# A change to a kernel

A Trainium2 kernel in raw Bass. Each change is traced through the code before it is run; then its result is given, and at the end why.

## The inputs

The reference program's inputs, by name, type and shape:

~~~text
x: float32 [4, 256, 128]
ctx_512: float32 [4, 1601, 64]
L0_attn_Wq: float32 [128, 256]
L0_attn_Wk: float32 [128, 256]
L0_attn_Wv: float32 [128, 256]
L0_attn_Wo: float32 [256, 128]
L0_xattn_Wk: float32 [128, 128]
L0_xattn_bk: float32 [128]
L0_xattn_Wq: float32 [128, 128]
L0_xattn_bq: float32 [128]
L0_xattn_Wv: float32 [128, 128]
L0_xattn_bv: float32 [128]
L0_xattn_Wck: float32 [64, 128]
L0_xattn_bck: float32 [128]
L0_xattn_Wcq: float32 [128, 128]
L0_xattn_bcq: float32 [128]
L0_xattn_Wcv: float32 [64, 128]
L0_xattn_bcv: float32 [128]
L0_xattn_Wp: float32 [128, 128]
L0_xattn_bp: float32 [128]
L0_ffn_gate_W: float32 [8, 128]
L0_ffn_W_gate: float32 [8, 512, 128]
L0_ffn_W_up: float32 [8, 512, 128]
L0_ffn_W_down: float32 [8, 128, 512]
L1_attn_w_qkv: float32 [3072, 128]
L1_attn_w_fproj: float32 [64, 32]
L1_attn_b_fproj: float32 [64]
L1_attn_w_out: float32 [128, 1024]
L1_attn_b_out: float32 [128]
L1_xattn_ln1_g: float32 [128]
L1_xattn_ln1_b: float32 [128]
L1_xattn_ln2_g: float32 [128]
L1_xattn_ln2_b: float32 [128]
L1_xattn_a1_wq: float32 [16, 128, 32]
L1_xattn_a1_wk: float32 [16, 128, 32]
L1_xattn_a1_wv: float32 [16, 128, 32]
L1_xattn_a1_li1_w: float32 [512, 128]
L1_xattn_a1_li1_b: float32 [128]
L1_xattn_a1_lnx_g: float32 [128]
L1_xattn_a1_lnx_b: float32 [128]
L1_xattn_a1_lny_g: float32 [128]
L1_xattn_a1_lny_b: float32 [128]
L1_xattn_a1_ln3_g: float32 [128]
L1_xattn_a1_ln3_b: float32 [128]
L1_xattn_a1_li2_w: float32 [128, 512]
L1_xattn_a1_li2_b: float32 [512]
L1_xattn_a1_li3_w: float32 [512, 128]
L1_xattn_a1_li3_b: float32 [128]
L1_xattn_a2_wq: float32 [16, 128, 32]
L1_xattn_a2_wk: float32 [16, 64, 32]
L1_xattn_a2_wv: float32 [16, 64, 32]
L1_xattn_a2_li1_w: float32 [512, 128]
L1_xattn_a2_li1_b: float32 [128]
L1_xattn_a2_lnx_g: float32 [128]
L1_xattn_a2_lnx_b: float32 [128]
L1_xattn_a2_lny_g: float32 [64]
L1_xattn_a2_lny_b: float32 [64]
L1_xattn_a2_ln3_g: float32 [128]
L1_xattn_a2_ln3_b: float32 [128]
L1_xattn_a2_li2_w: float32 [128, 512]
L1_xattn_a2_li2_b: float32 [512]
L1_xattn_a2_li3_w: float32 [512, 128]
L1_xattn_a2_li3_b: float32 [128]
L1_ffn_centroids: float32 [8, 128]
L1_ffn_ln_g: float32 [8, 128]
L1_ffn_ln_b: float32 [8, 128]
L1_ffn_w1: float32 [8, 512, 128]
L1_ffn_b1: float32 [8, 512]
L1_ffn_w2: float32 [8, 128, 512]
L1_ffn_b2: float32 [8, 128]
~~~

## The kernel

This version passes the check below. Parts that the changes do not touch are left out, as marked.

~~~python
from contextlib import ExitStack
import numpy as np
import concourse.bass as bass
from concourse import mybir
F32 = mybir.dt.float32
BF16 = mybir.dt.bfloat16
ALU = mybir.AluOpType
ACT = mybir.ActivationFunctionType
AX = mybir.AxisListType
P = 128
B = 4
N = 256
C = 128
CC = 64
T_CTX = 1601
KT_CTX = -(-T_CTX // P)
TAIL = T_CTX - (KT_CTX - 1) * P
NT = B * N // P
H = 16
BH = B * H
E = 8
F = 512
FB = F // P
# ... lines 24 to 26 left out
EXP_LN = "natural_log_exp_and_others"
SINK_ITERS = 20
SINK_EPS = 0.05
Q_PART = {1: (0, 0, 0, 1, 1, 2), 2: (0, 0, 1, 1, 0, 2)}
K_PART = {1: (0, 1, 2, 0, 1, 0), 2: (0, 1, 0, 1, 2, 0)}
# ... lines 32 to 34 left out
        self.base = CREDIT
    def at(self, n):
        return n + self.base
    def passed(self, n):
        self.base += n
class K:
    def __init__(self):
        self.sems = {}
def columns(widths):
    at, n = {}, 0
    for name, w in widths:
        at[name] = (n, w)
# ... lines 47 to 50 left out
WC0, WC0_N = columns([("ck", 128), ("cv", 128)])
# ... lines 52 to 55 left out
WC1, WC1_N = columns([("k", 512), ("v", 512)])
COL, COL_N = columns([("xk", 1), ("xq", 1), ("xcq", 1), ("xck", 1), ("fp", 1)]
# ... lines 58 to 64 left out
def sub(tensor, table, name, rows=P):
    a, w = table[name]
    return tensor[0:rows, a:a + w]
# ... lines 68 to 72 left out
def stage_setup(nc, k, ctx, d):
    def sb(name, shape, dt=F32):
        return ctx.enter_context(nc.sbuf_tensor(name, shape, dt))
    k.ps = ctx.enter_context(nc.psum_tensor("ps", [P, 8, 512], F32))
    k.x = sb("x", [P, NT, C])
    k.xT = sb("xT", [P, NT * P])
    k.ident = sb("ident", [P, P])
# ... lines 80 to 85 left out
    k.col = sb("col", [P, COL_N])
    k.row = sb("row", [P, ROW_N])
    k.eps = sb("eps", [P, 1])
# ... lines 89 to 97 left out
        k.sems[name] = Sem(ctx, nc, name)
    sems = k.sems
    with nc.Block() as block:
        @block.sync
        def _(sp):
            for s in sems.values():
                sp.sem_inc(s.s, CREDIT)
            sp.dma_start(k.col[:, :], d["col"]).then_inc(sems["loaded"].s, 16)
            sp.dma_start(k.row[:, :], d["row"].broadcast_to([P, ROW_N])).then_inc(sems["loaded"].s, 16)
            sp.dma_start(k.x[:, :, :], d["x"].rearrange("(t p) c -> p t c", p=P)).then_inc(sems["loaded"].s, 16)
    with nc.Block() as block:
        @block.sync
        def _(sp):
            sp.wait_ge(sems["loaded"].s, sems["loaded"].at(48))
# ... lines 112 to 136 left out
    sems["loaded"].passed(48)
    sems["filled"].passed(16)
def stage_norm(nc, k, src, dst, gain=None, shift=None):
    vec, act = k.sems["vec"], k.sems["act"]
# ... lines 141 to 166 left out
        def _(a):
            a.preload_act_table_set(EXP_LN)
            a.wait_ge(vec.s, vec.at(2))
            a.activation(k.ln_lg[:, :], k.ln_mv[:, :, 1], ACT.Ln, bias=k.eps[:, 0:1]).then_inc(act.s, 1)
            a.wait_ge(act.s, act.at(1))
            a.activation(k.ln_rs[:, :], k.ln_lg[:, :], ACT.Exp, scale=-0.5).then_inc(act.s, 1)
# ... lines 173 to 175 left out
    mm, read = k.sems["mm"], k.sems["read"]
    with nc.Block() as block:
        @block.tensor
        def _(pe):
            for t in range(NT):
                ins = pe.transpose(k.ps[:, t // 4, (t % 4) * P:(t % 4 + 1) * P], src[:, t, :], k.ident[:, :])
                if t % 4 == 3:
                    ins.then_inc(mm.s, 1)
# ... lines 184 to 195 left out
def stage_load(nc, k, moves):
    loaded = k.sems["loaded"]
    with nc.Block() as block:
        @block.sync
        def _(sp):
            for dst, src in moves:
                sp.dma_start(dst, src).then_inc(loaded.s, 16)
            sp.wait_ge(loaded.s, loaded.at(16 * len(moves)))
    loaded.passed(16 * len(moves))
class Scratch:
    def __init__(self, nc, name, D, T, which, exact=False, thin=False):
        self.D, self.T = D, T
# ... lines 208 to 212 left out
        shape = (3, BH * D, T) if thin else (self.passes, BH * D, self.spp, T)
        self.ap = nc.dram_tensor(name, shape, F32 if exact else BF16, kind="Internal").ap()
        part = (Q_PART if which == "q" else K_PART)[self.passes]
        self.part = part
# ... lines 217 to 228 left out
        self.stores = 1 if thin else len(self.moves)
        self.loads = 6 if thin else self.passes
    def store(self, sp, sem, row0, tile, col0, width):
        if self.thin:
            sp.dma_start(self.ap[:, bass.ds(row0, P), col0:col0 + width].rearrange("a r t -> r a t"),
                         tile[:, :, :]).then_inc(sem.s, 16)
            return
        for ps, slot, n, part, rep in self.moves:
            i = tile[:, part:part + 1, :].broadcast_to([P, n, width]) if rep else tile[:, part:part + n, :]
            sp.dma_start(self.ap[ps, bass.ds(row0, P), slot:slot + n, col0:col0 + width], i).then_inc(sem.s, 16)
    def load(self, sp, sem, dst, s, G):
        D, R = self.D, self.R
# ... lines 241 to 247 left out
        for ps in range(self.passes):
# ... lines 249 to 252 left out
        self.D, self.T = D, T
        self.DP = max(D, 32)
# ... lines 255 to 257 left out
    def store(self, sp, sem, b, t0, n, tile):
        sp.dma_start(self.ap[bass.ds(b * self.NB, self.NB), t0:t0 + n, :].rearrange("k t c -> t k c"),
                     tile[0:n, :].rearrange("p (k c) -> p k c", c=P)).then_inc(sem.s, 16)
RING = 4
LAG = 2
def stage_project(nc, k, name, heads, values):
    mm, read, act, vec, pool = (k.sems[n] for n in ("mm", "read", "act", "vec", "pool"))
    wrote = [k.sems["wrote%d" % n] for n in range(RING)]
    vwrote = [k.sems["vwrote%d" % n] for n in range(RING)]
    units = [(item, c) for item in heads for c in range(2)]
    U = len(units)
    NV = NT if values else 0
    stored = [0] * RING
    before = []
# ... lines 272 to 275 left out
        vsrc, vw, vbias, vals = values
        D, DP = vals.D, vals.DP
    with ExitStack() as ctx:
        full = ctx.enter_context(nc.sbuf_tensor(name + "_full", [P, RING, 512], F32))
        rest = ctx.enter_context(nc.sbuf_tensor(name + "_rest", [P, RING, 512], F32))
        part = ctx.enter_context(nc.sbuf_tensor(name + "_part", [P, RING, 3, 512], BF16))
# ... lines 282 to 286 left out
                    def _(v):
                        v.memset(vt[:, :, :], 1.0)
# ... lines 289 to 336 left out
            def _(g):
                for u in range(U):
                    g.wait_ge(vec.s, vec.at(firsts(u)))
                    g.tensor_tensor(rest[:, u % RING, :], full[:, u % RING, :], part[:, u % RING, 0, :],
                                    ALU.subtract).then_inc(pool.s, 1)
# ... lines 342 to 362 left out
def firsts(u):
    return 0 if u < 0 else u + 1 + max(0, u - LAG)
def seconds(u, total):
    return min(u + LAG + 1, total) + u + 1
def stage_attention(nc, k, name, T, scale, mask, qs, ks, vals, out):
# ... lines 368 to 370 left out
    passes, R, G, DP = qs.passes, qs.R, vals.G, vals.DP
# ... lines 372 to 374 left out
    ident = k.ident if fp32 else k.identb
# ... lines 376 to 391 left out
    PIECES = 2 if NSL == 2 else 4
    (scores, scores_read, negmax, shift_t, shift_in, st_ready, exp_done, probs_used, out_read,
     masked, vec, filled, divided, inverted) = (k.sems[n] for n in (
         "scores", "scores_read", "negmax", "shift_t", "shift_in", "st_ready", "exp_done", "probs_used",
         "out_read", "masked", "vec", "filled", "divided", "inverted"))
# ... lines 397 to 402 left out
    with ExitStack() as ctx:
        def sb(n, shape, dtype=F32):
            return ctx.enter_context(nc.sbuf_tensor(name + "_" + n, shape, dtype))
# ... lines 406 to 424 left out
        with nc.Block() as block:
# ... lines 426 to 663 left out
            def _(g_):
# ... lines 665 to 686 left out
                def both(s, buf, more=True):
# ... lines 688 to 695 left out
    for s_, n_ in [(scores, NS * NSL + 3 * folded), (scores_read, NS * NSL + 3 * folded), (negmax, NS),
                   (shift_t, NS), (shift_in, NS), (st_ready, NS * NG), (exp_done, NS * NG),
                   (probs_used, NS * NG), (out_read, NS), (divided, NS), (inverted, NS),
                   (masked, NS * NG if mask == "after" else 0), (vec, VI * NS), (filled, NF)] \
            + [(o, NS // NBUF * 16 * NDMA) for o in ops] + [(o, NS // 2 * 16 * NVD) for o in arrived]:
        s_.passed(n_)
def stage_output(nc, k, terms, w, bias):
    mm2, vec = k.sems["mm2"], k.sems["vec"]
    nb = w.shape[1] // C
    with nc.Block() as block:
        @block.gpsimd
        def _(g):
            if bias is not None:
                g.tensor_tensor(k.x[:, :, :], k.x[:, :, :], bias.unsqueeze(1).broadcast_to([P, NT, C]),
                                ALU.add).then_inc(k.sems["pool"].s, 1)
        @block.tensor
        def _(pe):
            for t in range(NT):
                todo = [(o, j) for o in terms for j in range(nb)]
                for n, (o, j) in enumerate(todo):
                    c0 = ((t // 2) * nb + j) * N + (t % 2) * P
# ... lines 717 to 721 left out
        def _(v):
            if bias is not None:
                v.wait_ge(k.sems["pool"].s, k.sems["pool"].at(1))
            for half in range(2):
                v.wait_ge(mm2.s, mm2.at(half + 1))
                xs = k.x[:, half * 4:half * 4 + 4, :].rearrange("p t c -> p (t c)")
                v.tensor_tensor(xs, k.ps[:, half, :], xs, ALU.add).then_inc(vec.s, 1)
# ... lines 729 to 732 left out
def stage_project_rotary(nc, k, w1, wf, qs, ks, values):
    mm, read, vec, pool, act = (k.sems[n] for n in ("mm", "read", "vec", "pool", "act"))
    wrote = (k.sems["wrote0"], k.sems["wrote1"])
    D = 64
    units = [(which, j, c) for which in "qk" for j in range(8) for c in range(2)]
    vunits = [(t, half) for t in range(NT) for half in range(2)]
    vwrote = [k.sems["vwrote%d" % n] for n in range(RING)]
    with ExitStack() as ctx:
        vt = ctx.enter_context(nc.sbuf_tensor("rot_vt", [P, RING, H * D], F32))
        fenc = ctx.enter_context(nc.sbuf_tensor("fenc", [P, N], F32))
        turned = ctx.enter_context(nc.sbuf_tensor("turned", [P, 2, 2, 512], F32))
        full = ctx.enter_context(nc.sbuf_tensor("rot_full", [P, 2, 512], F32))
        with nc.Block() as block:
            @block.tensor
            def _(pe):
                pe.matmul(k.ps[:, 7, 0:N], sub(wf, WF, "fp", 32), sub(wf, WF, "fourier", 32),
                          start=True, stop=True).then_inc(mm.s, 1)
            @block.scalar
            def _(a):
                a.wait_ge(mm.s, mm.at(1))
                a.activation(fenc[:, :], k.ps[:, 7, 0:N], ACT.Identity,
                             bias=sub(k.col, COL, "fp")).then_inc(act.s, 1)
        mm.passed(1)
        act.passed(1)
        with nc.Block() as block:
# ... lines 758 to 772 left out
            def _(v):
                for u, (which, j, c) in enumerate(units):
                    v.wait_ge(mm.s, mm.at(u + 1))
                    v.wait_ge(pool.s, pool.at(2 * (u - 1)))
                    for r, table in enumerate(("cos", "sin")):
                        v.tensor_tensor(turned[:, u % 2, r, :].rearrange("p (b n) -> p b n", b=2),
                                        k.ps[:, (u % 2) * 2 + r, :].rearrange("p (b n) -> p b n", b=2),
                                        sub(w1, W1, table).unsqueeze(1).broadcast_to([P, 2, N]),
                                        ALU.mult).then_inc(vec.s, 1)
            @block.gpsimd
            def _(g):
                for u, (which, j, c) in enumerate(units):
                    g.wait_ge(vec.s, vec.at(2 * u + 2))
                    g.wait_ge(wrote[u % 2].s, wrote[u % 2].at(16 * (u // 2)))
                    g.tensor_tensor(full[:, u % 2, :], turned[:, u % 2, 0, :], turned[:, u % 2, 1, :],
                                    ALU.add).then_inc(pool.s, 1)
                    g.wait_ge(pool.s, pool.at(2 * u + 1))
                    f3 = full[:, u % 2, :].rearrange("p (b n) -> p b n", b=2)
                    g.tensor_tensor(f3, f3, fenc[:, :].unsqueeze(1).broadcast_to([P, 2, N]),
                                    ALU.add).then_inc(pool.s, 1)
            @block.scalar
            def _(a):
                for u, (t, half) in enumerate(vunits):
                    a.wait_ge(mm.s, mm.at(len(units) + u + 1))
                    a.wait_ge(vwrote[t % RING].s, vwrote[t % RING].at(16 * (t // RING)))
                    a.activation(vt[:, t % RING, half * 512:(half + 1) * 512], k.ps[:, 4 + u % 4, :],
                                 ACT.Copy).then_inc(act.s, 1)
            @block.sync
            def _(sp):
                for u, (which, j, c) in enumerate(units):
                    sp.wait_ge(pool.s, pool.at(2 * u + 2))
                    dst = (qs if which == "q" else ks).ap[0].rearrange("(b r) s t -> r b (s t)", b=B)
                    sp.dma_start(dst[j * P:(j + 1) * P, 2 * c:2 * c + 2, :],
                                 full[:, u % 2, :].rearrange("p (b n) -> p b n", b=2)).then_inc(wrote[u % 2].s, 16)
# ... lines 807 to 809 left out
                for n in range(2):
                    sp.wait_ge(wrote[n].s, wrote[n].at(16 * len(units) // 2))
                for n in range(RING):
                    sp.wait_ge(vwrote[n].s, vwrote[n].at(16 * NT // RING))
    mm.passed(len(units) + len(vunits))
    vec.passed(2 * len(units))
    pool.passed(2 * len(units))
    act.passed(len(vunits))
    for w_ in vwrote:
# ... lines 819 to 1005 stand in the diff
        @block.tensor
        def _(pe):
            for t in range(NT):
                ins = pe.matmul(k.ps[:, 0, t * E:(t + 1) * E], k.xT[:, t * P:(t + 1) * P], w, start=True, stop=True)
            ins.then_inc(mm.s, 1)
        @block.vector
        def _(v):
            v.wait_ge(mm.s, mm.at(1))
            v.tensor_scalar(dst[:, :, :].rearrange("p t e -> p (t e)"), k.ps[:, 0, 0:NT * E], scale, None,
                            ALU.mult).then_inc(vec.s, 1)
    mm.passed(1)
    vec.passed(1)
def stage_sinkhorn(nc, k, la):
    mm, vec, act = k.sems["mm"], k.sems["vec"], k.sems["act"]
    with ExitStack() as ctx:
        def sb(n, shape):
            return ctx.enter_context(nc.sbuf_tensor("sink_" + n, shape, F32))
        mr, sm, lg = sb("mr", [P, NT]), sb("sm", [P, NT]), sb("lg", [P, NT])
# ... lines 1024 to 1031 left out
        with nc.Block() as block:
            @block.vector
            def _(v):
                with v.Fori(0, SINK_ITERS) as i:
                    v.tensor_reduce(mr[:, :], la[:, :, :], AX.X, ALU.max).then_inc(vec.s, 1)
                    v.wait_ge(vec.s, i * 10 + (1 + vec.base))
                    v.tensor_tensor(la[:, :, :], la[:, :, :], over_experts(mr[:, :]), ALU.subtract).then_inc(vec.s, 1)
                    v.wait_ge(act.s, i * 4 + (1 + act.base))
                    v.tensor_reduce(sm[:, :], ex[:, :, :], AX.X, ALU.add).then_inc(vec.s, 1)
                    v.wait_ge(act.s, i * 4 + (2 + act.base))
                    v.tensor_tensor(la[:, :, :], la[:, :, :], over_experts(lg[:, :]), ALU.subtract).then_inc(vec.s, 1)
                    v.wait_ge(vec.s, i * 10 + (4 + vec.base))
                    v.tensor_reduce(mc[:, :], la_et, AX.X, ALU.max).then_inc(vec.s, 1)
                    v.wait_ge(mm.s, i * 3 + (1 + mm.base))
                    v.tensor_reduce(m8[:, :], k.ps[0:E, 0, 0:P], AX.X, ALU.max).then_inc(vec.s, 1)
# ... lines 1047 to 1084 left out
def stage_top(nc, k, name, score, weight, top, gains=None):
    vec = k.sems["vec"]
    with ExitStack() as ctx:
        def sb(n, shape):
            return ctx.enter_context(nc.sbuf_tensor(name + "_" + n, shape, F32))
# ... lines 1090 to 1092 left out
        with nc.Block() as block:
            @block.vector
            def _(v):
# ... lines 1096 to 1100 left out
                def over(a):
                    return a[:, :].unsqueeze(2).broadcast_to([P, NT, E])
# ... lines 1103 to 1120 left out
def stage_experts(nc, k, name, srcT, w_in, w_down, weight, gated):
    mm, mm2, read, act, vec = (k.sems[n] for n in ("mm", "mm2", "read", "act", "vec"))
    weights = (k.sems["weights0"], k.sems["weights1"])
    nw = 2 if gated else 1
    U = 2 * FB
    with ExitStack() as ctx:
        def sb(n, shape, dtype=F32):
            return ctx.enter_context(nc.sbuf_tensor(name + "_" + n, shape, dtype))
# ... lines 1129 to 1134 left out
        with nc.Block() as block:
# ... lines 1136 to 1173 left out
            def _(a):
                def expert(e, par):
                    for c in range(2):
                        for f in range(FB):
# ... lines 1178 to 1182 left out
                            else:
                                a.wait_ge(mm2.s, e * 2 + (c - 1 + mm2.base))
                                a.activation(hid[:, f, c * 512:(c + 1) * 512], k.ps[:, u % 2, :], ACT.Relu,
                                             bias=b1[:, par, f:f + 1]).then_inc(act.s, 1)
# ... lines 1187 to 1228 left out
def stage_expert_bias(nc, k, weight, b2):
    mm, read = k.sems["mm"], k.sems["read"]
# ... lines 1231 to 1244 left out
            def _(v):
                v.wait_ge(mm.s, mm.at(1))
                v.tensor_copy(wT[:, :], k.ps[0:E, 0:2, :].rearrange("p a b -> p (a b)")).then_inc(read.s, 1)
                v.wait_ge(mm.s, mm.at(2))
                v.tensor_tensor(k.x[:, :, :].rearrange("p t c -> p (t c)"),
                                k.ps[:, 2:4, :].rearrange("p a b -> p (a b)"),
                                k.x[:, :, :].rearrange("p t c -> p (t c)"), ALU.add).then_inc(read.s, 1)
    mm.passed(2)
    read.passed(2)
def stage_mlp(nc, k, name, srcT, w2, b2, w3, bias):
    mm, mm2, act, vec = (k.sems[n] for n in ("mm", "mm2", "act", "vec"))
    with ExitStack() as ctx:
        hid = ctx.enter_context(nc.sbuf_tensor(name + "_hid", [P, FB, NT * P], F32))
        with nc.Block() as block:
            @block.gpsimd
            def _(g):
                g.tensor_tensor(k.x[:, :, :], k.x[:, :, :], bias.unsqueeze(1).broadcast_to([P, NT, C]), ALU.add)
            @block.tensor
            def _(pe):
                for u in range(2 * FB):
                    c, f = u // FB, u % FB
                    pe.wait_ge(act.s, act.at(u - 3))
                    pe.matmul(k.ps[:, u % 4, :], w2[:, f * P:(f + 1) * P], srcT[:, c * 512:(c + 1) * 512],
                              start=True, stop=True).then_inc(mm.s, 1)
            @block.scalar
            def _(a):
                for u in range(2 * FB):
                    c, f = u // FB, u % FB
                    a.wait_ge(mm.s, mm.at(u + 1))
                    a.activation(hid[:, f, c * 512:(c + 1) * 512], k.ps[:, u % 4, :], ACT.Gelu,
                                 bias=b2[:, f:f + 1]).then_inc(act.s, 1)
        mm.passed(2 * FB)
        act.passed(2 * FB)
        with nc.Block() as block:
            @block.tensor
            def _(pe):
                for t in range(NT):
                    for f in range(FB):
                        ins = pe.matmul(k.ps[:, t // 4, (t % 4) * P:(t % 4 + 1) * P], hid[:, f, t * P:(t + 1) * P],
                                        w3[:, f * C:(f + 1) * C], start=(f == 0), stop=(f == FB - 1))
                    if t % 4 == 3:
                        ins.then_inc(mm2.s, 1)
            @block.vector
            def _(v):
                for half in range(2):
                    v.wait_ge(mm2.s, mm2.at(half + 1))
                    xs = k.x[:, half * 4:half * 4 + 4, :].rearrange("p t c -> p (t c)")
                    v.tensor_tensor(xs, k.ps[:, half, :], xs, ALU.add).then_inc(vec.s, 1)
# ... lines 1293 to 1297 left out
        def _(g):
            if b is None:
                g.tensor_copy(dst[:, :, :], a[:, :, :])
            else:
                g.tensor_tensor(dst[:, :, :], a[:, :, :], b[:, :, :], ALU.add)
def stage_sigmoid_of_best(nc, k, logits, best, weight):
    vec, act = k.sems["vec"], k.sems["act"]
    with nc.Block() as block:
        @block.vector
        def _(v):
            v.tensor_reduce(best[:, :], logits[:, :, :], AX.X, ALU.max).then_inc(vec.s, 1)
            v.wait_ge(act.s, act.at(1))
            v.tensor_scalar(best[:, :], best[:, :], 1.0, None, ALU.add).then_inc(vec.s, 1)
# ... lines 1311 to 1316 left out
        def _(a):
            a.wait_ge(vec.s, vec.at(1))
            a.activation(best[:, :], best[:, :], ACT.Exp, scale=-1.0).then_inc(act.s, 1)
    vec.passed(3)
    act.passed(1)
def decoder(nc, d, out):
    k = K()
    with ExitStack() as whole:
        def sb_in(ctx, name, shape, dtype=F32):
            return ctx.enter_context(nc.sbuf_tensor(name, shape, dtype))
        stage_setup(nc, k, whole, d)
        def col(name, j=0, rows=P):
            a, w = COL[name]
            return k.col[0:rows, a + j:a + j + 1]
        def row(name):
# ... lines 1332 to 1339 stand in the diff
                q0, k0 = Scratch(nc, "q0", 16, N, "q"), Scratch(nc, "k0", 16, N, "k")
                v0 = Values(nc, "v0", 16, N)
                heads = [(k.xT, w0[:, W0[n][0] + j * P:W0[n][0] + (j + 1) * P], None, scr, j * P)
                         for n, scr in (("wq", q0), ("wk", k0)) for j in range(2)]
                stage_project(nc, k, "p0", heads, (k.xT, sub(w0, W0, "wv"), None, v0))
                stage_attention(nc, k, "a0", N, 8 ** -0.5, "causal", q0, k0, v0, o0)
                stage_output(nc, k, [o0], sub(w0, W0, "wo"), None)
            stage_norm(nc, k, k.x, k.x)
            stage_transpose(nc, k, k.x, [(k.xT, None, None)])
            with ExitStack() as c2:
                o1 = sb_in(c2, "o1", [P, BH // 4 * N])
                oc = sb_in(c2, "oc", [P, BH // 4 * N])
                q1, k1 = Scratch(nc, "q1", 8, N, "q"), Scratch(nc, "k1", 8, N, "k")
                qc, kc = Scratch(nc, "qc", 8, N, "q", thin=True), Scratch(nc, "kc", 8, T_CTX, "k", thin=True)
                v1, vc = Values(nc, "v1", 8, N), Values(nc, "vc", 8, T_CTX)
                heads = [(k.xT, sub(w0, W0, "xq"), col("xq"), q1, 0),
# ... lines 1356 to 1363 stand in the diff
            stage_norm(nc, k, k.x, k.x)
            stage_transpose(nc, k, k.x, [(k.xT, None, None)])
            with ExitStack() as c2:
                plan = sb_in(c2, "plan", [P, NT, E])
                kept = sb_in(c2, "kept", [P, NT, E])
                weight = sb_in(c2, "weight0", [P, NT, E])
                stage_logits(nc, k, sub(w0, W0, "gate"), plan, -1.0 / SINK_EPS)
# ... lines 1371 to 1377 left out
        with ExitStack() as ctx:
            w1 = sb_in(ctx, "w1", [P, W1_N])
            wf = sb_in(ctx, "wf", [32, WF_N])
            o2 = sb_in(ctx, "o2", [P, BH // 2 * N])
            q2, k2 = Scratch(nc, "q2", 64, N, "q", True), Scratch(nc, "k2", 64, N, "k", True)
            v2 = Values(nc, "v2", 64, N)
            stage_load(nc, k, [(w1[:, :], d["w1"]), (wf[:, :], d["wf"])])
            stage_project_rotary(nc, k, w1, wf, q2, k2, v2)
            stage_attention(nc, k, "a2", N, 64 ** -0.5, None, q2, k2, v2, o2)
            stage_output(nc, k, [o2], sub(w1, W1, "o"), row("out"))
# ... lines 1388 to 1400 stand in the diff
                stage_load(nc, k, [(wx[:, :], d["w" + unit])])
                stage_norm(nc, k, k.x, k.x, row(ln + "_g"), row(ln + "_b"))
                stage_add(nc, k, keep, k.x)
                stage_norm(nc, k, k.x, z)
                with ExitStack() as c2:
                    T = N if unit == "a1" else T_CTX
                    qs, ks = (Scratch(nc, unit + which, 32, n, which, thin=(unit == "a2"))
                              for which, n in (("q", N), ("k", T)))
                    vv = Values(nc, unit + "v", 32, T)
                    oo = sb_in(c2, unit + "o", [P, BH // 4 * N])
                    outs = [(k.xT, col(unit + "lnx_g"), col(unit + "lnx_b"))]
                    if unit == "a1":
                        outs.append((yT, col(unit + "lny_g"), col(unit + "lny_b")))
                    stage_transpose(nc, k, z, outs)
                    qa, ka = WX["q"][0], WX["k"][0]
                    heads = [(k.xT, wx[:, qa + j * P:qa + (j + 1) * P], None, qs, j * P) for j in range(4)]
                    if unit == "a1":
                        heads += [(yT, wx[:, ka + j * P:ka + (j + 1) * P], None, ks, j * P) for j in range(4)]
# ... lines 1419 to 1427 stand in the diff
                stage_norm(nc, k, k.x, z)
                stage_transpose(nc, k, z, [(k.xT, col(unit + "ln3_g"), col(unit + "ln3_b"))])
                stage_mlp(nc, k, "m" + unit, k.xT, sub(wx, WX, "li2"),
                          k.col[:, COL[unit + "li2_b"][0]:COL[unit + "li2_b"][0] + FB],
                          sub(wx, WX, "li3"), row(unit + "li3"))
                stage_add(nc, k, k.x, k.x, keep)
# ... lines 1434 to 1450 left out
        with nc.Block() as block:
            @block.sync
            def _(sp):
                o = k.sems["out"]
                sp.dma_start(out.rearrange("(t p) c -> p t c", p=P), k.x[:, :, :]).then_inc(o.s, 16)
                sp.wait_ge(o.s, o.at(16))
def layout(i):
    def pack(table, total, parts, rows=P):
# ... lines 1459 to 1482 left out
    turn = np.concatenate([np.arange(1, hd, 2), np.arange(0, hd, 2)])
    ff = np.arange(N, dtype=np.float32)[:, None] * np.arange(1, 17, dtype=np.float32)
    fourier = np.concatenate([np.sin(ff), np.cos(ff)], axis=-1).T
    wq, wk, wv = i["L1_attn_w_qkv"].reshape(3, H, hd, C)
# ... lines 1487 to 1491 left out
    col = {}
# ... lines 1493 to 1511 left out
        col[n] = i["L0_xattn_b" + n[1:]][:, None]
    col["fp"] = np.tile(i["L1_attn_b_fproj"], 2)[:, None]
# ... lines 1514 to 1516 left out
    row = {"xv": "L0_xattn_bv", "xcv": "L0_xattn_bcv", "xp": "L0_xattn_bp", "out": "L1_attn_b_out",
# ... lines 1518 to 1520 left out
    rows = {n: i[v][None, :] for n, v in row.items()}
# ... lines 1522 to 1541 left out
~~~

## The check

Each version is built for the chip and then run in the instruction-level simulator with its race detector on. The run must end, and the outputs must be finite and agree with the reference within bounds. A version can fail by a data race, a semaphore race, a deadlock, NaN or inf, wrong values, a read of memory that it has not written, or a refusal by the build. The simulator fills memory that was never written with NaN and refuses most reads of bytes that still belong to an earlier tile. The race detector takes semaphore waits and drains, with what follows from them, as order. Queue order serves between TensorE's matmuls and transposes, except in the row-tile case below; on another engine it does not order a compute instruction's write after an earlier compute instruction's read, whatever the distance. It also counts as data races, when nothing orders them, two engines on one PSUM bank and 32-partition quadrant, reads included; two matmuls from different row tiles of one tiling mode into one bank and quadrant; and two Pool instructions in which different Q7 cores both read or both write the same 16 partitions, the cores being counted from each operand's start partition. A wait on an engine's compute instruction covers its earlier compute instructions. Most reads of SBUF or PSUM bytes last written under another tensor's name are refused, padding included.

## Change 1, to the kernel above

~~~diff
--- before.py
+++ after.py
@@ -819,187 +819,206 @@
         w_.passed(16 * NT // RING)
     for n in range(2):
         wrote[n].passed(16 * len(units) // 2)
-def stage_context(nc, k, name, wk, wv, kbias, vbias, scratch, vals, ctxT=None, ctx_rows=None,
-                  gain=None, shift=None):
-    norm = ctx_rows is not None
+def stage_context_rows(nc, k, name, ctx_rows, gain, shift, cT):
+    mm, read, act, vec, loaded = (k.sems[n] for n in ("mm", "read", "act", "vec", "loaded"))
+    W = KT_CTX * P
+    quads = [(b, q) for b in range(B) for q in range(4)]
+    with ExitStack() as ctx:
+        def sb(n, shape, dtype=F32):
+            return ctx.enter_context(nc.sbuf_tensor(name + "_" + n, shape, dtype))
+        rows = sb("rows", [P, B, KT_CTX, CC])
+        square = sb("square", [P, 2, KT_CTX, CC])
+        total, mean, var, lg, rs = (sb(n, [P, B, KT_CTX]) for n in ("total", "mean", "var", "lg", "rs"))
+        with nc.Block() as block:
+            @block.gpsimd
+            def _(g):
+                g.memset(rows[:, :, KT_CTX - 1, :], 0.0)
+        with nc.Block() as block:
+            @block.sync
+            def _(sp):
+                for b in range(B):
+                    src = ctx_rows[b * T_CTX:(b + 1) * T_CTX, :]
+                    sp.dma_start(rows[:, b, 0:KT_CTX - 1, :], src[0:T_CTX - TAIL, :].rearrange(
+                        "(t p) c -> p t c", p=P)).then_inc(loaded.s, 16)
+                    sp.dma_start(rows[0:TAIL, b, KT_CTX - 1, :], src[T_CTX - TAIL:T_CTX, :]).then_inc(loaded.s, 16)
+                    sp.wait_ge(loaded.s, loaded.at(32 * (b + 1)))
+            def turn(v, b, q):
+                n = 512 if q < 3 else P
+                v.wait_ge(mm.s, mm.at(4 * b + q + 1))
+                v.tensor_scalar(cT[:, b * W + q * 512:b * W + q * 512 + n], k.ps[:, 4 * (b % 2) + q, 0:n], gain, shift,
+                                ALU.mult, ALU.add).then_inc(read.s, 1)
+            @block.vector
+            def _(v):
+                def over(a, b):
+                    return a[:, b, :].unsqueeze(2).broadcast_to([P, KT_CTX, CC])
+                for b in range(B):
+                    v.wait_ge(loaded.s, loaded.at(32 * (b + 1)))
+                    v.tensor_reduce(total[:, b, :], rows[:, b, :, :], AX.X, ALU.add).then_inc(vec.s, 1)
+                    v.wait_ge(vec.s, vec.at(6 * b + 1))
+                    v.tensor_scalar(mean[:, b, :], total[:, b, :], 1.0 / CC, None, ALU.mult).then_inc(vec.s, 1)
+                    v.wait_ge(vec.s, vec.at(6 * b + 2))
+                    v.tensor_tensor(rows[:, b, :, :], rows[:, b, :, :], over(mean, b), ALU.subtract).then_inc(vec.s, 1)
+                    v.wait_ge(act.s, act.at(3 * b + 1))
+                    v.tensor_reduce(total[:, b, :], square[:, b % 2, :, :], AX.X, ALU.add).then_inc(vec.s, 1)
+                    v.wait_ge(vec.s, vec.at(6 * b + 4))
+                    v.tensor_scalar(var[:, b, :], total[:, b, :], 1.0 / CC, None, ALU.mult).then_inc(vec.s, 1)
+                    v.wait_ge(act.s, act.at(3 * b + 3))
+                    v.tensor_tensor(rows[:, b, :, :], rows[:, b, :, :], over(rs, b), ALU.mult).then_inc(vec.s, 1)
+                    if b > 0:
+                        for q in range(4):
+                            turn(v, b - 1, q)
+                for q in range(4):
+                    turn(v, B - 1, q)
+            @block.scalar
+            def _(a):
+                a.preload_act_table_set(EXP_LN)
+                for b in range(B):
+                    a.wait_ge(vec.s, vec.at(6 * b + 3))
+                    a.activation(square[:, b % 2, :, :], rows[:, b, :, :], ACT.Square).then_inc(act.s, 1)
+                    a.wait_ge(vec.s, vec.at(6 * b + 5))
+                    a.activation(lg[:, b, :], var[:, b, :], ACT.Ln, bias=k.eps[:, 0:1]).then_inc(act.s, 1)
+                    a.wait_ge(act.s, act.at(3 * b + 2))
+                    a.activation(rs[:, b, :], lg[:, b, :], ACT.Exp, scale=-0.5).then_inc(act.s, 1)
+            @block.tensor
+            def _(pe):
+                for b in range(B):
+                    pe.wait_ge(vec.s, vec.at(6 * b + 6))
+                    if b > 1:
+                        pe.wait_ge(read.s, read.at(4 * (b - 1)))
+                    for t in range(KT_CTX):
+                        ins = pe.matmul(k.ps[:, 4 * (b % 2) + t // 4, (t % 4) * P:(t % 4 + 1) * P],
+                                        rows[:, b, t, :].unsqueeze(1).broadcast_to([P, 2, CC]), k.ident[:, :],
+                                        start=True, stop=True, is_transpose=True)
+                        if t % 4 == 3 or t == KT_CTX - 1:
+                            ins.then_inc(mm.s, 1)
+        mm.passed(4 * B)
+        read.passed(4 * B)
+        act.passed(3 * B)
+        vec.passed(6 * B)
+        loaded.passed(32 * B)
+def stage_context(nc, k, name, wk, wv, kbias, vbias, scratch, vals, cT, pitch):
     D, DP = vals.D, vals.DP
     HD = H * D
     widths = [401, 400, 400, 400]
     starts = [0, 401, 801, 1201]
-    units = [(j, c) for j in range(HD // P) for c in range(4)]
-    U = len(units)
-    NTR = 4 if norm else 0
-    RD = NTR + KT_CTX
-    MM = NTR + U + KT_CTX
-    ND = 16 * scratch.stores
-    NV = 2 * U + (3 if norm else 0)
-    NA = 2 * U + (2 if norm else 0)
-    NLOAD = 32 if norm else 16
-    VN = [len(range(r, KT_CTX, RING)) * 16 for r in range(RING)]
-    mm, read, act, vec, pool, loaded = (k.sems[n] for n in ("mm", "read", "act", "vec", "pool", "loaded"))
+    KU = HD // P * 4
+    keys = [(b, j, c) for b in range(B) for j in range(HD // P) for c in range(4)]
+    tiles = [(b, t) for b in range(B) for t in range(KT_CTX)]
+    NK, NVT = len(keys), len(tiles)
+    order = []
+    for n in range(NK):
+        order.append(("k", n))
+        order += [("v", t) for t in range(n * NVT // NK, (n + 1) * NVT // NK)]
+    kmm, vmm, act, vec, pool, read = (k.sems[n] for n in ("mm", "mm2", "act", "vec", "pool", "read"))
     wrote = [k.sems["wrote%d" % n] for n in range(RING)]
     vwrote = [k.sems["vwrote%d" % n] for n in range(RING)]
-    va, vv = act.base + NA - 2 * U, vec.base + NV - 2 * U
+    ND = 16 * scratch.stores
     with ExitStack() as ctx:
         def sb(n, shape, dtype=F32):
             return ctx.enter_context(nc.sbuf_tensor(name + "_" + n, shape, dtype))
-        cT = sb("cT", [CC, KT_CTX * P if norm else T_CTX])
-        full = sb("full", [P, RING, 401])
         rest = sb("rest", [P, RING, 401])
         part = sb("part", [P, RING, 3, 401], BF16)
         vt = sb("vt", [P, RING, H * DP])
-        if norm:
-            rows = sb("rows", [P, KT_CTX, CC])
-            st = sb("st", [P, KT_CTX, 6])
-            mv = sb("mv", [P, KT_CTX, 2])
-            lg = sb("lg", [P, KT_CTX])
-            rs = sb("rs", [P, KT_CTX])
+        if DP > D:
+            with nc.Block() as block:
+                @block.vector
+                def _(v):
+                    v.memset(vt[:, :, :], 1.0)
         with nc.Block() as block:
-            @block.gpsimd
-            def _(g):
-                if norm:
-                    g.memset(rows[:, KT_CTX - 1, :], 0.0)
+            @block.tensor
+            def _(pe):
+                for what, n in order:
+                    if what == "k":
+                        b, j, c = keys[n]
+                        if n >= 4:
+                            pe.wait_ge(vec.s, vec.at(n - 3))
+                        pe.matmul(k.ps[:, n % 4, 0:widths[c]], wk[0:CC, j * P:(j + 1) * P],
+                                  cT[0:CC, b * pitch + starts[c]:b * pitch + starts[c] + widths[c]],
+                                  start=True, stop=True).then_inc(kmm.s, 1)
+                    else:
+                        b, t = tiles[n]
+                        m = P if t < KT_CTX - 1 else TAIL
+                        if n >= 4:
+                            pe.wait_ge(read.s, read.at(n - 3))
+                        pe.matmul(k.ps[0:m, 4 + n % 4, 0:HD], cT[CC:P, b * pitch + t * P:b * pitch + t * P + m], wv[CC:P, :],
+                                  start=True, stop=True).then_inc(vmm.s, 1)
+            @block.scalar
+            def _(a):
+                for n in range(NK + LAG):
+                    if n < NK:
+                        W = widths[keys[n][2]]
+                        a.wait_ge(kmm.s, kmm.at(n + 1))
+                        if n >= RING:
+                            a.wait_ge(wrote[n % RING].s, wrote[n % RING].at(n // RING * ND))
+                        o, i = part[:, n % RING, 0, 0:W], k.ps[:, n % 4, 0:W]
+                        if kbias is None:
+                            a.activation(o, i, ACT.Copy).then_inc(act.s, 1)
+                        else:
+                            a.activation(o, i, ACT.Identity, bias=kbias).then_inc(act.s, 1)
+                    if n >= LAG:
+                        m, W = n - LAG, widths[keys[n - LAG][2]]
+                        a.wait_ge(vec.s, vec.at(m + 1))
+                        a.activation(part[:, m % RING, 1, 0:W], rest[:, m % RING, 0:W], ACT.Copy).then_inc(act.s, 1)
             @block.vector
             def _(v):
-                if DP > D:
-                    v.memset(vt[:, :, :], 1.0)
-        with nc.Block() as block:
-            @block.sync
-            def _(sp):
-                with sp.Fori(0, B) as b:
-                    sp.wait_ge(mm.s, b * MM + mm.base)
-                    if norm:
-                        src = ctx_rows[bass.ds(b * T_CTX, T_CTX), :]
-                        sp.dma_start(rows[:, 0:KT_CTX - 1, :], src[0:T_CTX - TAIL, :].rearrange(
-                            "(t p) c -> p t c", p=P)).then_inc(loaded.s, 16)
-                        sp.dma_start(rows[0:TAIL, KT_CTX - 1, :], src[T_CTX - TAIL:T_CTX, :]).then_inc(loaded.s, 16)
-                    else:
-                        sp.dma_start(cT[:, :], ctxT[:, bass.ds(b * T_CTX, T_CTX)]).then_inc(loaded.s, 16)
-                    for u, (j, c) in enumerate(units):
-                        sp.wait_ge(vec.s, b * NV + (seconds(u, U) + vv))
-                        scratch.store(sp, wrote[u % RING], b * HD + j * P, part[:, u % RING, :, 0:widths[c]],
-                                      starts[c], widths[c])
-                    for t in range(KT_CTX):
-                        sp.wait_ge(read.s, b * RD + (NTR + t + 1 + read.base))
-                        vals.store(sp, vwrote[t % RING], b, t * P, P if t < KT_CTX - 1 else TAIL,
-                                   vt[:, t % RING, :])
-                for n in range(RING):
-                    sp.wait_ge(wrote[n].s, wrote[n].at(B * U // RING * ND))
-                    sp.wait_ge(vwrote[n].s, vwrote[n].at(B * VN[n]))
-            @block.tensor
-            def _(pe):
-                with pe.Fori(0, B) as b:
-                    if norm:
-                        pe.wait_ge(vec.s, b * NV + (3 + vec.base))
-                        pe.wait_ge(read.s, b * RD + read.base)
-                        pe.transpose(k.ps[:, 4, 0:P], k.x[:, 0, :], k.ident[:, :])
-                        for t in range(KT_CTX):
-                            ins = pe.transpose(k.ps[0:CC, 4 + t // 4, (t % 4) * P:(t % 4 + 1) * P],
-                                               rows[:, t, :], k.ident[:, :])
-                            if t % 4 == 3 or t == KT_CTX - 1:
-                                ins.then_inc(mm.s, 1)
-                        pe.wait_ge(read.s, b * RD + (NTR + read.base))
-                    else:
-                        pe.wait_ge(loaded.s, b * NLOAD + (NLOAD + loaded.base))
-                    for u, (j, c) in enumerate(units):
-                        pe.wait_ge(act.s, b * NA + (firsts(u - 4) + va))
-                        pe.matmul(k.ps[:, u % 4, 0:widths[c]], wk[:, j * P:(j + 1) * P],
-                                  cT[:, starts[c]:starts[c] + widths[c]], start=True, stop=True).then_inc(mm.s, 1)
-                    for t in range(KT_CTX):
-                        n = P if t < KT_CTX - 1 else TAIL
-                        pe.wait_ge(read.s, b * RD + ((NTR + t - 3 if t > 3 else NTR) + read.base))
-                        pe.matmul(k.ps[0:n, 4 + t % 4, 0:HD], cT[:, t * P:t * P + n], wv,
-                                  start=True, stop=True).then_inc(mm.s, 1)
-            @block.scalar
-            def _(a):
-                if norm:
-                    a.preload_act_table_set(EXP_LN)
-                with a.Fori(0, B) as b:
-                    if norm:
-                        a.wait_ge(vec.s, b * NV + (2 + vec.base))
-                        a.activation(lg[:, :], mv[:, :, 1], ACT.Ln, bias=k.eps[:, 0:1]).then_inc(act.s, 1)
-                        a.wait_ge(act.s, b * NA + (1 + act.base))
-                        a.activation(rs[:, :], lg[:, :], ACT.Exp, scale=-0.5).then_inc(act.s, 1)
-                    for u in range(U + LAG):
-                        if u < U:
-                            W = widths[units[u][1]]
-                            i, o = k.ps[:, u % 4, 0:W], full[:, u % RING, 0:W]
-                            a.wait_ge(mm.s, b * MM + (NTR + u + 1 + mm.base))
-                            if kbias is None:
-                                a.activation(o, i, ACT.Copy).then_inc(act.s, 1)
-                            else:
-                                a.activation(o, i, ACT.Identity, bias=kbias).then_inc(act.s, 1)
-                        if u >= LAG:
-                            w_, W = u - LAG, widths[units[u - LAG][1]]
-                            a.wait_ge(pool.s, b * U + (w_ + 1 + pool.base))
-                            a.activation(part[:, w_ % RING, 1, 0:W], rest[:, w_ % RING, 0:W],
-                                         ACT.Copy).then_inc(act.s, 1)
-            @block.vector
-            def _(v):
-                def value_tile(b, t):
-                    n = P if t < KT_CTX - 1 else TAIL
-                    v.wait_ge(mm.s, b * MM + (NTR + U + t + 1 + mm.base))
-                    r = t % RING
-                    v.wait_ge(vwrote[r].s, b * VN[r] + (16 * (t // RING) + vwrote[r].base))
-                    o = vt[0:n, r, :].rearrange("p (h d) -> p h d", d=DP)[:, :, 0:D]
-                    i = k.ps[0:n, 4 + t % 4, 0:HD].rearrange("p (h d) -> p h d", d=D)
+                for what, n in order:
+                    if what == "k":
+                        W = widths[keys[n][2]]
+                        v.wait_ge(act.s, act.at(firsts(n)))
+                        if n >= RING:
+                            v.wait_ge(pool.s, pool.at(n - RING + 1))
+                        v.scalar_tensor_tensor(out=rest[:, n % RING, 0:W], in0=k.ps[:, n % 4, 0:W],
+                                               scalar=0.0 if kbias is None else kbias,
+                                               in1=part[:, n % RING, 0, 0:W], op0=ALU.add,
+                                               op1=ALU.subtract).then_inc(vec.s, 1)
+                        continue
+                    t = tiles[n][1]
+                    m = P if t < KT_CTX - 1 else TAIL
+                    v.wait_ge(vmm.s, vmm.at(n + 1))
+                    if n >= RING:
+                        v.wait_ge(vwrote[n % RING].s, vwrote[n % RING].at(16 * (n // RING)))
+                    o = vt[0:m, n % RING, :].rearrange("p (h d) -> p h d", d=DP)[:, :, 0:D]
+                    i = k.ps[0:m, 4 + n % 4, 0:HD].rearrange("p (h d) -> p h d", d=D)
                     if vbias is None:
                         v.tensor_copy(o, i).then_inc(read.s, 1)
                     else:
-                        v.tensor_tensor(o, i, vbias[0:n, :].rearrange("p (h d) -> p h d", d=D),
+                        v.tensor_tensor(o, i, vbias[0:m, :].rearrange("p (h d) -> p h d", d=D),
                                         ALU.add).then_inc(read.s, 1)
-                with v.Fori(0, B) as b:
-                    if norm:
-                        v.wait_ge(loaded.s, b * NLOAD + (NLOAD + loaded.base))
-                        for t in range(KT_CTX):
-                            ins = v.bn_stats(st[:, t, :], rows[:, t, :])
-                        ins.then_inc(vec.s, 1)
-                        v.wait_ge(vec.s, b * NV + (1 + vec.base))
-                        v.memset(lg[:, :], 0.0)
-                        for t in range(KT_CTX):
-                            ins = v.bn_aggr(mv[:, t, :], st[:, t, :])
-                        ins.then_inc(vec.s, 1)
-                        v.wait_ge(act.s, b * NA + (2 + act.base))
-                        for t in range(KT_CTX):
-                            ins = v.tensor_scalar(rows[:, t, :], rows[:, t, :], mv[:, t, 0:1], rs[:, t:t + 1],
-                                                  ALU.subtract, ALU.mult)
-                        ins.then_inc(vec.s, 1)
-                        for q in range(NTR):
-                            n = 512 if q < 3 else P
-                            v.wait_ge(mm.s, b * MM + (q + 1 + mm.base))
-                            v.tensor_scalar(cT[:, q * 512:q * 512 + n], k.ps[0:CC, 4 + q, 0:n], gain, shift,
-                                            ALU.mult, ALU.add).then_inc(read.s, 1)
-                    for u in range(U + LAG):
-                        if u < U:
-                            W = widths[units[u][1]]
-                            v.wait_ge(act.s, b * NA + (firsts(u) + va))
-                            s_ = wrote[u % RING]
-                            v.wait_ge(s_.s, b * (U // RING * ND) + (u // RING * ND + s_.base))
-                            v.tensor_copy(part[:, u % RING, 0, 0:W], full[:, u % RING, 0:W]).then_inc(vec.s, 1)
-                        if u >= LAG:
-                            w_, W = u - LAG, widths[units[u - LAG][1]]
-                            v.wait_ge(act.s, b * NA + (seconds(w_, U) + va))
-                            v.tensor_tensor(part[:, w_ % RING, 2, 0:W], rest[:, w_ % RING, 0:W],
-                                            part[:, w_ % RING, 1, 0:W], ALU.subtract).then_inc(vec.s, 1)
-                    for t in range(KT_CTX):
-                        value_tile(b, t)
             @block.gpsimd
             def _(g):
-                with g.Fori(0, B) as b:
-                    for u, (j, c) in enumerate(units):
-                        W = widths[c]
-                        g.wait_ge(vec.s, b * NV + (firsts(u) + vv))
-                        g.tensor_tensor(rest[:, u % RING, 0:W], full[:, u % RING, 0:W], part[:, u % RING, 0, 0:W],
-                                        ALU.subtract).then_inc(pool.s, 1)
-    mm.passed(B * MM)
-    read.passed(B * RD)
-    act.passed(B * NA)
-    vec.passed(B * NV)
-    pool.passed(B * U)
-    loaded.passed(B * NLOAD)
+                for n in range(NK):
+                    W = widths[keys[n][2]]
+                    g.wait_ge(act.s, act.at(seconds(n, NK)))
+                    g.tensor_tensor(part[:, n % RING, 2, 0:W], rest[:, n % RING, 0:W], part[:, n % RING, 1, 0:W],
+                                    ALU.subtract).then_inc(pool.s, 1)
+            def put(sp, n):
+                b, j, c = keys[n]
+                sp.wait_ge(pool.s, pool.at(n + 1))
+                scratch.store(sp, wrote[n % RING], b * HD + j * P, part[:, n % RING, :, 0:widths[c]],
+                              starts[c], widths[c])
+            @block.sync
+            def _(sp):
+                for what, n in order:
+                    if what == "v":
+                        b, t = tiles[n]
+                        sp.wait_ge(read.s, read.at(n + 1))
+                        vals.store(sp, vwrote[n % RING], b, t * P, P if t < KT_CTX - 1 else TAIL, vt[:, n % RING, :])
+                    if what == "k" and n >= 2:
+                        put(sp, n - 2)
+                for n in range(NK - 2, NK):
+                    put(sp, n)
+                for n in range(RING):
+                    sp.wait_ge(wrote[n].s, wrote[n].at(NK // RING * ND))
+                    sp.wait_ge(vwrote[n].s, vwrote[n].at(NVT // RING * 16))
+    kmm.passed(NK)
+    vmm.passed(NVT)
+    act.passed(2 * NK)
+    vec.passed(NK)
+    pool.passed(NK)
+    read.passed(NVT)
     for n in range(RING):
-        wrote[n].passed(B * U // RING * ND)
-        vwrote[n].passed(B * VN[n])
+        wrote[n].passed(NK // RING * ND)
+        vwrote[n].passed(NVT // RING * 16)
 def stage_logits(nc, k, w, dst, scale):
     mm, vec = k.sems["mm"], k.sems["vec"]
     with nc.Block() as block:
@@ -1332,8 +1351,8 @@
             return sub(k.row, ROW, name)
         with ExitStack() as ctx:
             w0 = sb_in(ctx, "w0", [P, W0_N])
-            wc0 = sb_in(ctx, "wc0", [CC, WC0_N])
-            stage_load(nc, k, [(w0[:, :], d["w0"]), (wc0[:, :], d["wc0"])])
+            wc0 = sb_in(ctx, "wc0", [P, WC0_N])
+            stage_load(nc, k, [(w0[:, :], d["w0"]), (wc0[0:CC, :], d["wc0"]), (wc0[CC:P, :], d["wc0"])])
             stage_transpose(nc, k, k.x, [(k.xT, None, None)])
             with ExitStack() as c2:
                 o0 = sb_in(c2, "o0", [P, BH // 4 * N])
@@ -1356,8 +1375,11 @@
                          (k.xT, sub(w0, W0, "xk"), col("xk"), k1, 0),
                          (k.xT, sub(w0, W0, "xcq"), col("xcq"), qc, 0)]
                 stage_project(nc, k, "p1", heads, (k.xT, sub(w0, W0, "xv"), row("xv"), v1))
-                stage_context(nc, k, "c0", sub(wc0, WC0, "ck", CC), sub(wc0, WC0, "cv", CC), col("xck"),
-                              row("xcv"), kc, vc, ctxT=d["ctxT"])
+                with ExitStack() as c3:
+                    cT0 = sb_in(c3, "cT0", [P, B * T_CTX])
+                    stage_load(nc, k, [(cT0[0:CC, :], d["ctxT"]), (cT0[CC:P, :], d["ctxT"])])
+                    stage_context(nc, k, "c0", sub(wc0, WC0, "ck"), sub(wc0, WC0, "cv"), col("xck"),
+                                  row("xcv"), kc, vc, cT0, T_CTX)
                 stage_attention(nc, k, "a1", N, 8 ** -0.5, "causal", q1, k1, v1, o1)
                 stage_attention(nc, k, "ac", T_CTX, 8 ** -0.5, None, qc, kc, vc, oc)
                 stage_output(nc, k, [o1, oc], sub(w0, W0, "xp"), row("xp"))
@@ -1388,13 +1410,14 @@
         stage_norm(nc, k, k.x, k.x)
         with ExitStack() as ctx:
             wx = sb_in(ctx, "wx", [P, WX_N])
-            wc1 = sb_in(ctx, "wc1", [CC, WC1_N])
+            wc1 = sb_in(ctx, "wc1", [P, WC1_N])
             xx = sb_in(ctx, "xx", [P, NT, C])
             keep = sb_in(ctx, "keep", [P, NT, C])
             z = sb_in(ctx, "z", [P, NT, C])
             yT = sb_in(ctx, "yT", [P, NT * P])
             cent = sb_in(ctx, "cent", [P, E])
-            stage_load(nc, k, [(cent[:, :], d["cent"]), (wc1[:, :], d["wc1"])])
+            lny = COL["a2lny_g"][0]
+            stage_load(nc, k, [(k.col[CC:P, lny:lny + 2], d["col"][0:CC, lny:lny + 2]), (cent[:, :], d["cent"]), (wc1[0:CC, :], d["wc1"]), (wc1[CC:P, :], d["wc1"])])
             stage_add(nc, k, xx, k.x)
             for unit in ("a1", "a2"):
                 ln = "ln1" if unit == "a1" else "ln2"
@@ -1419,9 +1442,11 @@
                     stage_project(nc, k, "p" + unit, heads,
                                   (yT, sub(wx, WX, "v"), None, vv) if unit == "a1" else None)
                     if unit == "a2":
-                        stage_context(nc, k, "c1", sub(wc1, WC1, "k", CC), sub(wc1, WC1, "v", CC), None,
-                                      None, ks, vv, ctx_rows=d["ctx"], gain=col("a2lny_g", rows=CC),
-                                      shift=col("a2lny_b", rows=CC))
+                        with ExitStack() as c3:
+                            cT1 = sb_in(c3, "cT1", [P, B * KT_CTX * P])
+                            stage_context_rows(nc, k, "c1", d["ctx"], col("a2lny_g"), col("a2lny_b"), cT1)
+                            stage_context(nc, k, "c1", sub(wc1, WC1, "k"), sub(wc1, WC1, "v"), None,
+                                          None, ks, vv, cT1, KT_CTX * P)
                     stage_attention(nc, k, "t" + unit, T, 32 ** -0.5, "after" if unit == "a1" else None,
                                     qs, ks, vv, oo)
                     stage_output(nc, k, [oo], sub(wx, WX, "li1"), row(unit + "li1"))
~~~

### Trace

1. The hunks, in order.
 - New `stage_context_rows`: tensors `rows`, `square`, `total`, `mean`, `var`, `lg`, `rs`; PSUM banks 0-7; semaphores mm, read, act, vec, loaded; output `cT`.
 - `stage_context` rewritten: batches unrolled, keys in banks 0-3 on partitions 0:64, values in banks 4-7 on partitions 64:128; semaphores mm, mm2, act, vec, pool, read, wrote*, vwrote*. `full` is gone.
 - `wc0` and `wc1` grow to 128 rows, loaded twice.
 - `cT0` is loaded twice from `d["ctxT"]`; `cT1` comes from the rows stage.
 - `k.col[CC:P, lny:lny + 2]` is loaded from rows 0:64 of `d["col"]`.

2. Rows load. `g.memset(rows[:, :, KT_CTX - 1, :], 0.0)` has its own Block. Then each b issues two DMAs (1536 rows, then TAIL = 1601-1536 = 65) and SP waits `32 * (b + 1)` before the next pair. Could Vector's wait pass on a mixture of increments? At b=0 only two DMAs exist and 32 is their full sum; b=1 is issued after that. The count is exact. Rows 65..127 of the last tile hold zeros, so no unwritten byte is read and Ln sees eps.

3. Vector and Scalar chain, b=0: reduce vec 1, mean vec 2 (waits 1), in-place subtract vec 3 (waits 2, which also covers the reduce's read of `rows`), Square waits vec 3 and gives act 1. The second reduce waits act 1 and overwrites `total`, whose reader was vec 2, already waited. `var` waits vec 4; Ln waits vec 5; Exp waits act 2 and gives act 3; the multiply waits act 3, so Square's read is closed. For b=2, `square[:, 0]` is rewritten after vec 15, beyond vec 4 that read it. For b=3 the totals are vec 24 and act 12, which match `passed(6 * B)` and `passed(3 * B)`.

4. Transposes. PE waits `6 * b + 6`; increments come at t=3, 7, 11, 12: four per b. Banks are 4*(b%2)+t//4, so b=0 uses 0-3, b=1 uses 4-7, b=2 again 0-3 after `read.at(4)`. Turns of batch 0 run in Vector's iteration b=1, before anything depends on b=2, so there is no cycle. Does a turn read a bank that PE still writes? Turn q waits mm 4b+q+1, whose increment sits on the bank's last transpose. Bank sharing is closed.

5. The operand `rows[:, b, t, :].unsqueeze(1).broadcast_to([P, 2, CC])` is a stationary [128, 2x64] with a zero step, so M=128, and the output is the 64 transposed rows twice. The old call `pe.transpose(k.ps[0:CC, ...], rows[:, t, :], k.ident)` has the same operand order: data stationary, identity moving, as the Trainium skill's TensorE page gives `out = in.T @ identity`. The SBUF page allows later dims as element steps, and partition still comes from dim 0. Whether the builder accepts a zero step in the stationary operand is not stated there; nothing printed forbids it. All 128 PSUM rows are written before a turn reads `0:n`, n=512 or 128 for bank 3.

6. Gain and shift now need 128 rows. `lny:lny + 2` assumes `a2lny_b` follows `a2lny_g`; that COL line is left out. The load writes under `k.col` itself, in a stage with its own final wait at 16*4. No ordering fault; the adjacency stays an assumption.

7. Key path. c0: HD=128, NK=16; c1: HD=512, NK=64; NVT=52. Is `firsts(n)` right for the new Scalar order? Iteration n issues first n then second n-2: before and including first 5 there are 6 firsts and 3 seconds = 9; `firsts(5)` = 5+1+3 = 9. `seconds(5, 16)` = 8+6 = 14: iteration 7 has 8 firsts and seconds 0..5. For the last, `seconds(15,16)` = 32 = `2 * NK`. The counts hold.

8. Reuse of slots. PE key n=4 waits vec 1: Vector's subtraction 0 came after act first 0, so both bank readers are done. Scalar first 4 waits wrote[0] at 16 (thin, stores=1, ND=16), and second 0 already waited vec 1, which read `part[...,0]`. Vector n=4 waits pool 1; Pool 0 waits act seconds(0)=4, so Scalar's read of `rest` slot 0 is closed too. Pool's write of part 2 in slot 0 follows first 4, which follows the old store. Each wrote semaphore has one DMA in flight.

9. `scalar_tensor_tensor` has one PSUM input, `part` from SBUF and an immediate or [P,1] scalar; the VectorE limit of one PSUM tensor is met. It gives (psum + bias) - bf16 part. Pool touches only SBUF.

10. Values. PE tile n waits read n-3, Vector waits vwrote[n%4] at 16*(n//4). n=4 in bank 4 waits read 1. The tail is m=65 throughout; `vt` is memset in its own Block when DP > D (c0), and c1 has D=DP=32 and writes all columns. Final counts: 52/4*16 = 208, consistent.

11. Row tiles: keys are on partitions 0:64, values on 64:128, so queue order does not serve between them. Do they share a bank? Keys `n % 4`, values `4 + n % 4`: never. Completion is on separate semaphores kmm and vmm, so no wait takes one tile's progress for the other's. Banks left by the earlier stage are separated by the Block.

12. Deadlock in the interleaving. c0 places 3 or 4 value tiles per key. Vector at tile n in group K needs store n-4, at the latest in group K-1, after SP's `put(K - 3)`. That needs Pool K-3, hence Scalar iteration K-1 and key K-1 on PE, all earlier than the blocked place. First K needs store K-4, which SP issues at key K-2. At the end, puts NK-2 and NK-1 follow. No cycle; c1 is sparser and the same argument holds.

13. Memory and names. `cT1` is 26,624 B, `rows` 13,312 B, `square` 6,656 B; the second stage has 26,624 + 6,416 + 9,624 + 8,192 B. Growth over the old stage is about 10 KiB; the full sum cannot be formed. The names `c1_rows` and `c1_rest` do not collide. Keys read up to b*pitch+1601, all written.

14. Forecast: no printed line leaves a fault open. The riskiest new access is value matmuls on a second row tile beside key matmuls; the disjoint banks `n % 4` and `4 + n % 4` close it. What remains is acceptance of the broadcast stationary operand and the unseen COL order. A pass is expected.

Verdict before the run: it passes the check (chance of passing: 77 in 100).

### Result

The version was refused by the build.

~~~text
AssertionError: matmul: the stationary operand (lhsT) lowers to [[3328, 128], [0, 2], [1, 64]], which must be a [K, M] pattern with exactly one free dimension (got 3 dims including the partition dim); slice or rearrange lhsT so its free dims merge (the compiler back end: "RHS AP can only have one free dimension")
  line 1564, in kernel: decoder(nc, d, out)
  line 1447, in decoder: stage_context_rows(nc, k, "c1", d["ctx"], col("a2lny_g"), col("a2lny_b"), cT1)
  line 882, in stage_context_rows: @block.tensor
  line 889, in _: ins = pe.matmul(k.ps[:, 4 * (b % 2) + t // 4, (t % 4) * P:(t % 4 + 1) * P],
~~~

## Trying a fix

The build refuses the stationary operand of the transpose in `stage_context_rows`. Its pattern is [[3328, 128], [0, 2], [1, 64]]: 3328 is the row of `rows`, B * KT_CTX * CC = 4 * 13 * 64, and [0, 2] is the step of zero that `.unsqueeze(1).broadcast_to([P, 2, CC])` adds. A step of 0 over 2 cannot merge with a step of 1 over 64, so two free dimensions remain where one is allowed. The change's broadcast line set it off; the other printed stationary operands are plain slices. A repair that leaves `turn` as it is must still fill PSUM partitions 0:64 and 64:128 with the same transpose. Two plain transposes of `rows[:, b, t, :]`, one per half, do that. Storing the rows twice would also serve, but needs another 13,312 bytes per partition.

~~~diff
--- before.py
+++ after.py
@@ -887,7 +887,7 @@
                         pe.wait_ge(read.s, read.at(4 * (b - 1)))
                     for t in range(KT_CTX):
-                        ins = pe.matmul(k.ps[:, 4 * (b % 2) + t // 4, (t % 4) * P:(t % 4 + 1) * P],
-                                        rows[:, b, t, :].unsqueeze(1).broadcast_to([P, 2, CC]), k.ident[:, :],
-                                        start=True, stop=True, is_transpose=True)
+                        for lo in (0, CC):
+                            ins = pe.transpose(k.ps[lo:lo + CC, 4 * (b % 2) + t // 4, (t % 4) * P:(t % 4 + 1) * P],
+                                               rows[:, b, t, :], k.ident[:, :])
                         if t % 4 == 3 or t == KT_CTX - 1:
                             ins.then_inc(mm.s, 1)
~~~

Each stationary operand is now [128, 64] with one free dimension, the form the old stage used. Both transposes contract over all 128 partitions, so they share one row tile and differ in column tile; their quadrants are disjoint. The increment stays on the later one, so the mm count remains 16. New risk lies in the output that starts at partition 64. The space total, the left-out COL order and what the compiler back end and the simulator say of the row-tiled value matmuls were never reached and weigh more. Chance of passing: 76 in 100.

The patched version was refused by the build.

~~~text
DOES NOT COMPILE: (Matmult: I-13385)Source Kernel "kernel:"File "kernel.py",line 890 [INTERNAL_ERROR] [NCC_IBIR151] PSUM partition on transpose matrix multiplication outputs must be 0, got partition 64 instead!
[cut]
~~~

### A second try, on top of the first

The first fault is gone: both stationary operands were accepted. The first patch fell short, because its second transpose brought a refusal of its own. The message names kernel line 890, the `pe.transpose` in the new loop, and says that a transpose's PSUM output must start at partition 0, not 64. With `lo = CC` the output is `k.ps[64:128, ...]`. The message is cut after its stack lines. Partitions 64:128 are needed, because the value matmuls read `cT[CC:P, ...]`. The rule named is for transpose outputs only, so the lower half keeps its transpose and the upper half takes a plain matmul of the same operands. Its product with `k.ident` is `rows[:, b, t, :]` turned, with one free dimension in each operand and no new tensor.

~~~diff
--- before.py
+++ after.py
@@ -887,7 +887,8 @@
                         pe.wait_ge(read.s, read.at(4 * (b - 1)))
                     for t in range(KT_CTX):
-                        for lo in (0, CC):
-                            ins = pe.transpose(k.ps[lo:lo + CC, 4 * (b % 2) + t // 4, (t % 4) * P:(t % 4 + 1) * P],
-                                               rows[:, b, t, :], k.ident[:, :])
+                        pe.transpose(k.ps[0:CC, 4 * (b % 2) + t // 4, (t % 4) * P:(t % 4 + 1) * P],
+                                     rows[:, b, t, :], k.ident[:, :])
+                        ins = pe.matmul(k.ps[CC:P, 4 * (b % 2) + t // 4, (t % 4) * P:(t % 4 + 1) * P],
+                                        rows[:, b, t, :], k.ident[:, :], start=True, stop=True)
                         if t % 4 == 3 or t == KT_CTX - 1:
                             ins.then_inc(mm.s, 1)
~~~

The only transpose left starts at partition 0, as in the old stage. The plain matmul carries the mm increment, comes last in each tile, and its `start=True` touches only the quadrants of 64:128. Both the transpose and the matmul start, so nothing accumulates. The upper half is now a float32 product with ones and zeros, whose rounding should stay well within bounds. Unreached so far are the space total, the COL order and the build's view of the value matmuls. Chance of passing: 77 in 100.

The patched version passed the check.

The run confirms the pair of a transpose at partition 0 and a plain matmul at 64; it was not run on a chip. The patch cures the fault for the check, giving up one instruction per tile for both halves. "Unreached so far are the space total" and "the build's view of the value matmuls" go too far: the first patch was refused by the compiler back end, so the builder had by then traced the whole kernel, its tensors and value matmuls included. What the back end would say of those matmuls was still open.

## Why change 1 failed

Two rules decide the case, both worded by the build's messages. Outside DoubleRow, the stationary operand of a matmul must lower to a [K, M] pattern with exactly one free dimension. The builder asserts this while the instruction is traced, before anything runs. The second is the compiler back end's, and it showed only after the first was met: the PSUM output of a float32 transpose like these must begin at the first partition. A plain matmul's output may begin at a later column tile, where the Trainium skill's TensorE page takes the column tile from the output's start partition.

Before the change neither rule was touched. The old stage turned `rows[:, t, :]`, a single run, into `k.ps[0:CC, ...]`, and nothing had to land in the upper half.

On a chip. The build refuses this version, so no program exists and nothing reaches a chip.

The trace in hindsight. Step 5 went wrong. It reached the operand and wrote "Whether the builder accepts a zero step in the stationary operand is not stated there; nothing printed forbids it", closing on the absence of a rule. The skill's SBUF page, which it cited, describes later element steps in operands generally; the builder's limit on the stationary operand is narrower. The step wrote "[128, 2x64] with a zero step" but did not ask whether the two free dims merge into one, though the full pattern could be written from the shape of `rows`. The printed code showed the contrast: the transposes visible there take one run, such as `src[:, t, :]`, and the other broadcasts stand on Vector, Pool and DMA operands. The limit itself is worded only in the message; the printed code could raise the suspicion.

The second rule did not concern the version traced, whose output began at partition 0; it met only the first patch.

Step 14 named this acceptance as remaining doubt but ranked the row tiles as riskiest, and its "no printed line leaves a fault open" was wrong: the broadcast line is printed. Step 13's sum is right for the printed tensors: 26,624 + 6,416 + 9,624 + 8,192 B. The patched version keeps the bank split, the semaphore counts of steps 3, 4, 7 and 10, and the `lny:lny + 2` load.

To carry over. When a change feeds a matmul's stationary operand through `unsqueeze` and `broadcast_to`, write out its [step, count] list and check that the free dims merge into one; a zero step before a run of 64 does not merge. When a repair moves a transpose's PSUM output, check that it still starts at partition 0.
